# A change to a kernel

A Trainium2 kernel in Tile for eight cores. Each change is traced through the code before it is run; then its result is given, and at the end why.

## The inputs

From the reference program:

~~~python
kernel_name = 'mk_macaron_d1_jaxref_r8_d07b52'
~~~

The reference program's inputs, by name, type and shape, before any split over the cores:

~~~text
L0_attn_x: bfloat16 [4, 1024, 128]
L0_attn_w_qkv: bfloat16 [128, 384]
L0_attn_w_proj: bfloat16 [128, 128]
L0_ffn_router_w: bfloat16 [128, 14]
L0_ffn_rms_w: bfloat16 [14, 128]
L0_ffn_w1: bfloat16 [14, 128, 256]
L0_ffn_w2: bfloat16 [14, 256, 128]
L0_ffn_rms_w_s: bfloat16 [2, 128]
L0_ffn_w1_s: bfloat16 [2, 128, 256]
L0_ffn_w2_s: bfloat16 [2, 256, 128]
~~~

## The kernel

This version passes the check below.

~~~python
import math
import ml_dtypes
import numpy as np
import concourse.bass as bass
from concourse import mybir
from concourse.libnrt import PhysicalAddress, get_dma_mask_from_physical, logical_to_physical_core_id
F32 = mybir.dt.float32
BF16 = mybir.dt.bfloat16
U32 = mybir.dt.uint32
ACT = mybir.ActivationFunctionType
ALU = mybir.AluOpType
AX = mybir.AxisListType
EPS = 1e-5
RMS_EPS = 1.1920929e-07
GATE_EPS = 1e-9
NODE = 128
CHIP = 8
H, DH = 16, 8
SCALE = DH ** -0.5
def input_shard_spec():
    return {"L0_attn_x": (("core_a", "core_b"), None, None)}
def _bf(a):
    return np.asarray(a, np.float32).astype(ml_dtypes.bfloat16)
def _split3(v):
    v = np.asarray(v, np.float64)
    hi = _bf(v).astype(np.float64)
    mid = _bf(v - hi).astype(np.float64)
    lo = _bf(v - hi - mid).astype(np.float64)
    return hi, mid, lo
def _tables():
    slopes = np.array([2.0 ** (-0.5 * (i + 1)) for i in range(H)]) / SCALE
    hi, mid, lo = _split3(slopes)
    kc = np.zeros((2, 128, 8, 2, 64), np.float32)
    qc = np.zeros((2, 128, 512), np.float32)
    mk = np.zeros((2, 128, 64), np.float32)
    sc = np.zeros((128, 8), np.float32)
    u = np.arange(512)
    for par in range(2):
        tok_own = 2 * u + par
        tok_peer = 2 * u + 1 - par
        for r in range(4):
            for s, tok in enumerate((tok_own, tok_peer)):
                t2 = tok.reshape(8, 64)
                for j in range(3):
                    kc[par, 32 * r + 8 + j, :, s, :] = 8 * (t2 // 8)
                    kc[par, 32 * r + 11 + j, :, s, :] = t2 % 8
            for j in range(2):
                qc[par, 32 * r + 14 + j] = 128 * (u // 64) + 64
        w = np.arange(64)
        ktok = np.concatenate([2 * w + par, 2 * w + 1 - par])
        qtok = 2 * w + par
        mk[par] = (ktok[:, None] <= qtok[None, :])
    for g in range(4):
        for r in range(4):
            h = 4 * g + r
            for j in range(2):
                sc[32 * r + 8 + 3 * j, g] = hi[h]
                sc[32 * r + 9 + 3 * j, g] = mid[h]
                sc[32 * r + 10 + 3 * j, g] = lo[h]
                sc[32 * r + 14 + j, 4 + g] = -(hi, mid)[j][h]
    return kc.reshape(2, 128, 1024), qc, mk, sc
def kernel(tc, ins, outs):
    nc = tc.nc
    x_in = ins["L0_attn_x"]
    out = outs[0]
    kc_np, qc_np, mk_np, sc_np = _tables()
    kc_d = nc.inline_tensor(_bf(kc_np), name="kc_tab")
    qc_d = nc.inline_tensor(_bf(qc_np), name="qc_tab")
    mk_d = nc.inline_tensor(_bf(mk_np), name="mk_tab")
    sc_d = nc.inline_tensor(sc_np, name="sc_tab")
    idf_d = nc.inline_tensor(np.eye(128, dtype=np.float32), name="idf_tab")
    idb_d = nc.inline_tensor(_bf(np.eye(128)), name="idb_tab")
    misc_np = np.zeros((128, 24), np.float32)
    misc_np[:, 0:14] = np.arange(14)[None, :]
    misc_np[:, 16:20] = -0.5
    misc_d = nc.inline_tensor(misc_np, name="misc_tab")
    gd = [nc.dram_tensor("gates_dram%d" % s, [14, n], BF16) for s, n in enumerate((512, 256, 256))]
    par = nc.sync.partition_id() % 2
    with (
        tc.sbuf_pool(name="const", bufs=1) as cp,
        tc.sbuf_pool(name="big", bufs=1) as bp,
        tc.sbuf_pool(name="work", bufs=2) as wp,
        tc.sbuf_pool(name="abuf", bufs=14) as ap_,
        tc.sbuf_pool(name="gbuf", bufs=4) as gp_,
        tc.sbuf_pool(name="pbuf", bufs=6) as pp_,
        tc.psum_pool(name="pz", bufs=3) as pz,
        tc.psum_pool(name="pacc", bufs=1) as pacc,
        tc.psum_pool(name="pm", bufs=1) as pm,
    ):
        xt = bp.tile([128, 4, 128], BF16, name="xt")
        xv = x_in[0].rearrange("(t p two) d -> two p t d", two=2, p=128)
        nc.sync.dma_start(xt[:], xv[bass.ds(par, 1)].squeeze(0))
        rms_b = cp.tile([16, 128], BF16, name="rms_b")
        nc.scalar.dma_start(rms_b[0:2, :], ins["L0_ffn_rms_w_s"][:])
        nc.scalar.dma_start(rms_b[2:16, :], ins["L0_ffn_rms_w"][:])
        idb = cp.tile([128, 128], BF16, name="idb")
        nc.scalar.dma_start(idb[:], idb_d[:])
        w1 = bp.tile([128, 16, 256], BF16, name="w1")
        w2 = bp.tile([128, 16, 2, 128], BF16, name="w2")
        nc.scalar.dma_start(w1[:, 0:2], ins["L0_ffn_w1_s"][:].rearrange("e d f -> d e f"))
        misc = cp.tile([128, 24], F32, name="misc")
        nc.scalar.dma_start(misc[:], misc_d[:])
        idf = cp.tile([128, 128], F32, name="idf")
        nc.scalar.dma_start(idf[:], idf_d[:])
        nc.sync.dma_start(w1[:, 2:6], ins["L0_ffn_w1"][0:4].rearrange("e d f -> d e f"))
        rw_b = cp.tile([128, 14], BF16, name="rw_b")
        nc.scalar.dma_start(rw_b[:], ins["L0_ffn_router_w"][:])
        nc.scalar.dma_start(w2[:, 0:2], ins["L0_ffn_w2_s"][:].rearrange("e (p c) d -> p e c d", c=2))
        for a, b in ((4, 10), (10, 14)):
            nc.sync.dma_start(w1[:, 2 + a:2 + b], ins["L0_ffn_w1"][a:b].rearrange("e d f -> d e f"))
        for a, b in ((0, 4), (4, 10), (10, 14)):
            nc.sync.dma_start(w2[:, 2 + a:2 + b], ins["L0_ffn_w2"][a:b].rearrange("e (p c) d -> p e c d", c=2))
        wqkv = bp.tile([128, 3, 4, 4, 8], BF16, name="wqkv")
        nc.sync.dma_start(wqkv[:], ins["L0_attn_w_qkv"][:].rearrange("d (t g r k) -> d t g r k", t=3, g=4, r=4))
        wpj = bp.tile([128, 128], BF16, name="wpj")
        nc.sync.dma_start(wpj[:], ins["L0_attn_w_proj"][:])
        kc = bp.tile([128, 2, 512], BF16, name="kc")
        nc.sync.dma_start(kc[:], kc_d[:].rearrange("two p (s n) -> two p s n", s=2)[bass.ds(par, 1)].squeeze(0))
        qc = bp.tile([128, 512], BF16, name="qc")
        nc.sync.dma_start(qc[:], qc_d[:][bass.ds(par, 1)].squeeze(0))
        mk = cp.tile([128, 64], BF16, name="mk")
        nc.sync.dma_start(mk[:], mk_d[:][bass.ds(par, 1)].squeeze(0))
        sc = cp.tile([128, 8], F32, name="sc")
        nc.sync.dma_start(sc[:], sc_d[:])
        warm = cp.tile([128, 512], BF16, name="warm")
        nc.vector.memset(warm[:], 0.0)
        tl = cp.tile([128, 8], F32, name="tl")
        nc.vector.memset(tl[:], 0.0)
        nc.scalar.activation(tl[:], tl[:], ACT.Silu)
        def warmup(n):
            for _ in range(n):
                wz = pz.tile([128, 512], F32, name="wz", tag="z")
                nc.tensor.matmul(wz[:], warm[:, 0:128], warm[:], start=True, stop=True)
        rw32 = cp.tile([128, 14], F32, name="rw32")
        rmsT = cp.tile([128, 16], F32, name="rmsT")
        w1s = bp.tile([128, 16, 256], BF16, name="w1s")
        wqa = bp.tile([128, 2, 4, 4, 32], BF16, name="wqa")
        vaug = bp.tile([128, 8, 16, 32], BF16, name="vaug")
        hown = bp.tile([128, 2, 256], BF16, name="hown")
        hpeer = bp.tile([128, 2, 256], BF16, name="hpeer")
        kaug = [bp.tile([128, 2, 512], BF16, name="kaug%d" % g) for g in range(4)]
        qaug = [bp.tile([128, 512], BF16, name="qaug%d" % g) for g in range(4)]
        x1 = bp.tile([128, 4, 128], F32, name="x1")
        x2 = bp.tile([128, 4, 128], F32, name="x2")
        obuf = bp.tile([128, 4, 4, 2, 128], BF16, name="obuf")
        def prep_w1(e, eng):
            eng.tensor_scalar(w1s[:, e], w1[:, e], rmsT[:, e:e + 1], None, ALU.mult)
        def ln_stats(src, n):
            mv = wp.tile([128, n, 2], F32, name="mv%d" % n)
            st = wp.tile([128, n, 6], F32, name="st%d" % n)
            for t in range(n):
                nc.vector.bn_stats(st[:, t], src[:, t])
            for t in range(n):
                nc.vector.bn_aggr(mv[:, t], st[:, t])
            return mv
        class Pre:
            pass
        def g_norm(p, src, n, h32_eng):
            mv = ln_stats(src, n)
            ab = wp.tile([128, 2, n], F32, name="ab%d" % n)
            nc.vector.tensor_scalar(ab[:, 1], mv[:, :, 1], 1.0 + RMS_EPS, RMS_EPS * EPS, ALU.mult, ALU.add)
            pw = wp.tile([128, 2, n], F32, name="pw%d" % n)
            nc.gpsimd.tensor_tensor(pw[:, 1], ab[:, 1], misc[:, 16:16 + n], ALU.pow)
            nc.vector.tensor_scalar(ab[:, 0], mv[:, :, 1], EPS, None, ALU.add)
            nc.gpsimd.tensor_tensor(pw[:, 0], ab[:, 0], misc[:, 16:16 + n], ALU.pow)
            yield
            xs = wp.tile([128, n, 128], F32, name="xs%d" % n)
            for t in range(n):
                nc.vector.tensor_scalar(xs[:, t], src[:, t], mv[:, t, 0:1], pw[:, 1, t:t + 1], ALU.subtract, ALU.mult)
            yield
            tp = pm.tile([128, n, 128], F32, name="tp%d" % n, tag="m")
            for t in range(n):
                nc.tensor.transpose(tp[:, t], xs[:, t], idf[:])
            h16 = wp.tile([128, 128 * n], BF16, name="h16_%d" % n)
            p.h16 = [h16[:, 256 * i:256 * i + 256] for i in range(n // 2)]
            tpf = tp[:].rearrange("p t n -> p (t n)")
            for i in range(n // 2):
                nc.vector.tensor_copy(p.h16[i], tpf[:, 256 * i:256 * i + 256])
            p.h32 = wp.tile([128, 128 * n], F32, name="h32_%d" % n)
            if h32_eng is nc.scalar:
                nc.scalar.activation(p.h32[:], tpf, ACT.Copy)
            else:
                nc.vector.tensor_copy(p.h32[:], tpf)
            p.ir = wp.tile([128, n], F32, name="ir%d" % n)
            nc.vector.tensor_tensor(p.ir[:], pw[:, 0], ab[:, 1], ALU.mult)
            nc.vector.tensor_tensor(p.ir[:], p.ir[:], pw[:, 1], ALU.mult)
        def g_gates(p, n, dram):
            W = lambda shape, dt, name: wp.tile(shape, dt, name="%s_%d" % (name, n))
            lp = pm.tile([128, n, 14], F32, name="lp%d" % n, tag="m")
            for t in range(n):
                nc.tensor.matmul(lp[:, t], p.h32[:, 128 * t:128 * t + 128], rw32[:], start=True, stop=True)
            lg = W([128, n, 14], F32, "lg")
            nc.vector.tensor_tensor(lg[:], lp[:], p.ir[:].unsqueeze(2).to_broadcast([128, n, 14]), ALU.mult)
            m8 = W([128, n, 8], F32, "m8")
            i8 = W([128, n, 8], U32, "i8")
            for t in range(n):
                nc.vector.max(m8[:, t], lg[:, t])
            ee = W([128, n, 2, 14], F32, "ee")
            d = W([128, n, 14], F32, "d")
            nc.vector.tensor_tensor(d[:], lg[:], m8[:, :, 0:1].to_broadcast([128, n, 14]), ALU.subtract)
            for t in range(n):
                nc.vector.max_index(i8[:, t], m8[:, t], lg[:, t])
            yield
            th = W([128, n, 14], F32, "th")
            nc.scalar.activation(th[:], d[:], ACT.Tanh, scale=0.5)
            idx = W([128, n, 2], F32, "idx")
            nc.vector.tensor_copy(idx[:], i8[:, :, 0:2])
            io = misc[:, 0:14].unsqueeze(1).to_broadcast([128, n, 14])
            o1 = W([128, n, 14], F32, "o1")
            o2 = W([128, n, 14], F32, "o2")
            nc.vector.tensor_tensor(o1[:], io, idx[:, :, 0:1].to_broadcast([128, n, 14]), ALU.is_equal)
            nc.vector.tensor_tensor(o2[:], io, idx[:, :, 1:2].to_broadcast([128, n, 14]), ALU.is_equal)
            yield
            nc.vector.tensor_scalar(th[:], th[:], -1.0, 1.0, ALU.mult, ALU.add)
            nc.vector.tensor_tensor(o1[:], o1[:], o2[:], ALU.add)
            rc = W([128, n, 14], F32, "rc")
            nc.vector.reciprocal(rc[:], th[:])
            nc.vector.tensor_scalar(ee[:, :, 0], rc[:], 2.0, -1.0, ALU.mult, ALU.add)
            nc.vector.tensor_tensor(ee[:, :, 1], ee[:, :, 0], o1[:], ALU.mult)
            yield
            sm = W([128, n, 2], F32, "sm")
            nc.vector.tensor_reduce(sm[:], ee[:], AX.X, ALU.add)
            dn = W([128, n], F32, "dn")
            nc.vector.scalar_tensor_tensor(dn[:], sm[:, :, 0], GATE_EPS, sm[:, :, 1], ALU.mult, ALU.add)
            nc.vector.reciprocal(dn[:], dn[:])
            gt = W([128, n, 14], F32, "gt")
            nc.vector.tensor_tensor(gt[:], ee[:, :, 1], dn[:].unsqueeze(2).to_broadcast([128, n, 14]), ALU.mult)
            yield
            gp = pm.tile([14, n, 128], F32, name="gp%d" % n, tag="m")
            for t in range(n):
                nc.tensor.transpose(gp[:, t], gt[:, t], idf[:])
            gT = W([14, 128 * n], BF16, "gT")
            nc.vector.tensor_copy(gT[:], gp[:])
            nc.sync.dma_start(dram[:], gT[:])
            G = W([128, n // 2, 14, 256], BF16, "G")
            for i in range(n // 2):
                nc.sync.dma_start(G[:, i, 0:6], dram[0:6, 256 * i:256 * i + 256].partition_broadcast(128))
                nc.sync.dma_start(G[:, i, 6:14], dram[6:14, 256 * i:256 * i + 256].partition_broadcast(128))
            p.G = [G[:, i] for i in range(n // 2)]
        def run(*gens):
            for g in gens:
                for _ in g:
                    pass
        def new_y():
            return pacc.tile([128, 2, 2, 128], F32, name="y", tag="acc")
        def u_z(k, h16):
            z = pz.tile([128, 2, 2, 256], F32, name="z", tag="z")
            for e in range(2):
                for c in range(2):
                    nc.tensor.matmul(z[:, e, c], w1s[:, 2 * k + e, c::2], h16, start=True, stop=True)
            a = ap_.tile([128, 2, 2, 256], BF16, name="a")
            nc.scalar.activation(a[:], z[:], ACT.Silu)
            return a
        def u_gate(k, G, a, eng):
            if k == 0:
                return a
            a2 = gp_.tile([128, 2, 2, 256], BF16, name="a2")
            gv = G[:, 2 * k - 2:2 * k].unsqueeze(2).to_broadcast([128, 2, 2, 256])
            eng.tensor_tensor(a2[:], a[:], gv, ALU.mult)
            return a2
        def u_y(k, a, y, first):
            for t in range(2):
                for e in range(2):
                    for c in range(2):
                        nc.tensor.matmul(
                            y[:, t], a[:, e, c, 128 * t:128 * t + 128], w2[:, 2 * k + e, c],
                            start=(first and t == 0 and e == 0 and c == 0), stop=(k == 7 and e == 1 and c == 1),
                            skip_group_check=True,
                        )
        def g_attn_h(s):
            mv = ln_stats(x1[:, 2 * s:2 * s + 2], 2)
            va = wp.tile([128, 2], F32, name="va")
            nc.vector.tensor_scalar(va[:], mv[:, :, 1], EPS, None, ALU.add)
            rs = wp.tile([128, 2], F32, name="rs")
            nc.gpsimd.tensor_tensor(rs[:], va[:], misc[:, 16:18], ALU.pow)
            yield
            hn = wp.tile([128, 2, 128], BF16, name="hn")
            for t in range(2):
                nc.vector.tensor_scalar(hn[:, t], x1[:, 2 * s + t], mv[:, t, 0:1], rs[:, t:t + 1], ALU.subtract, ALU.mult)
            yield
            tp = pm.tile([128, 256], BF16, name="tpb", tag="m")
            for t in range(2):
                nc.tensor.transpose(tp[:, 128 * t:128 * t + 128], hn[:, t], idb[:])
            nc.vector.tensor_copy(hown[:, s], tp[:])
        def phys(logical):
            return logical_to_physical_core_id(logical, 0, trn_type="TRN2")
        def engines(src, dst, n, skip=0):
            free = get_dma_mask_from_physical(src, dst)
            got = [e for e in range(16) if free >> e & 1][skip:skip + n]
            assert len(got) == n, (src, dst, free)
            return sum(1 << e for e in got)
        def send_peer(cc, s):
            for arm in tc.SwitchCoreId([mybir.EngineType.Pool], n=NODE):
                me = arm.pa.phys
                base = arm.logical - arm.logical % CHIP
                peer = phys(base + ((arm.logical % CHIP) ^ 1))
                pa = PhysicalAddress.from_phys(peer)
                cc.remote_dma(
                    hpeer[:, s], hown[:, s], remote_sem=cc.sems[s], pid=pa.pnc, routing_id=pa.rid,
                    dma_engine_mask=engines(me, peer, 8),
                )
            cc.wait_inc(cc.sems[s], 8, acquire=[hpeer[:, s]])
        def send_root(cc, s, fin):
            for arm in tc.SwitchCoreId([mybir.EngineType.Pool], n=NODE):
                me = arm.pa.phys
                rank = arm.logical % CHIP
                root = phys(arm.logical - rank)
                pa = PhysicalAddress.from_phys(root)
                for t in range(2):
                    cc.remote_dma(
                        obuf[:, 2 * s + t, rank // 2, rank % 2], fin[:, t], remote_sem=cc.sems[2 + s], pid=pa.pnc, routing_id=pa.rid,
                        dma_engine_mask=engines(me, root, 4, 4 * t),
                    )
                if rank == 0:
                    cc.wait_inc(cc.sems[2 + s], 64, acquire=[obuf[:, 2 * s:2 * s + 2]])
        def ho(s):
            return hown[:, s].rearrange("p (a n) -> p a n", a=4)
        def hp(s):
            return hpeer[:, s].rearrange("p (a n) -> p a n", a=4)
        def do_q(s, g):
            qp = pm.tile([128, 256], F32, name="qp", tag="m")
            nc.tensor.matmul(qp[:], wqa[:, 0, g].rearrange("d r k -> d (r k)"), hown[:, s], start=True, stop=True)
            nc.vector.scalar_tensor_tensor(qaug[g][:, 256 * s:256 * s + 256], qp[:], sc[:, g:g + 1], qc[:, 256 * s:256 * s + 256], ALU.add, ALU.add)
        def do_k(s, g):
            kp = pm.tile([128, 4, 2, 64], F32, name="kp", tag="m")
            wk = wqa[:, 1, g].rearrange("d r k -> d (r k)")
            nc.tensor.matmul(kp[:, :, 0], wk, ho(s), start=True, stop=True)
            nc.tensor.matmul(kp[:, :, 1], wk, hp(s), start=True, stop=True)
            nc.vector.scalar_tensor_tensor(kaug[g][:, s], kp[:].rearrange("p a b n -> p (a b n)"), sc[:, 4 + g:5 + g], kc[:, s], ALU.add, ALU.add)
        def do_v(s):
            wv = wqkv[:, 2].rearrange("d g r k -> d (g r k)")
            vp = pm.tile([128, 4, 16, 8], F32, name="vp", tag="m")
            for i, hx in enumerate((ho(s), hp(s))):
                for b in range(4):
                    nc.tensor.matmul(vp[64 * i:64 * i + 64, b].rearrange("p h k -> p (h k)"), hx[:, b], wv, start=True, stop=True, tile_position=(0, 64 * i))
            nc.vector.tensor_copy(vaug[:, 4 * s:4 * s + 4, :, 0:8].rearrange("p b h k -> p (b h) k"), vp[:].rearrange("p b h k -> p (b h) k"))
        def g_qk(s, gs, first_v=False):
            for n, g in enumerate(gs):
                if not (s and g < 0):
                    do_k(s, g)
                yield
                if first_v and n == 0:
                    do_v(s)
                    yield
        def g_q(s, gs):
            for g in gs:
                do_q(s, g)
                yield
        def s_units(s, gs):
            b = 4 * s
            units = []
            for g in gs:
                for rp in range(2):
                    if s:
                        units.append((rp, 512, [(g, 0, 0, 256, 0), (g, 1, 0, 256, 256)], False))
                        units.append((rp, 512, [(g, 2, 0, 256, 0), (g, 3, 0, 256, 256)], False))
                    units.append((rp, 512, [
                        (g, b, 0, 256, 192), (g, b + 3, 192, 64, 0), (g, b + 2, 128, 64, 64), (g, b + 1, 64, 64, 128),
                        (g, b + 2, 192, 64, 448)], True))
            for rp in range(2):
                units.append((rp, 256, [(gs[0], b + 1, 128, 128, 0), (gs[1], b + 1, 128, 128, 128)], False))
            return units
        def attention(hooks):
            units = []
            for s in range(2):
                for gs in ((0, 1), (2, 3)):
                    us = s_units(s, gs)
                    for n, u in enumerate(us):
                        units.append((s, gs, n, len(us), u))
            accs = {}
            done = {}
            seen = set()
            pend = []
            def pv(item):
                s, gs, n, tot, (rp, wid, pieces, masked), P = item
                if (s, gs[0]) not in accs:
                    pair = pacc.tile([128, 2, 256], F32, name="acc", tag="acc")
                    for n2, g in enumerate(gs):
                        accs[(s, g)] = pair[:, n2]
                for g, kb, q0, w, o in pieces:
                    for i in range(2):
                        r = 2 * rp + i
                        nc.tensor.matmul(
                            accs[(s, g)][32 * r:32 * r + 32, q0:q0 + w], vaug[:, kb, 4 * g + r], P[:, i, o:o + w],
                            start=(s, gs, r) not in seen, stop=(n >= tot - 2),
                            tile_position=(0, 32 * r), skip_group_check=True,
                        )
                        seen.add((s, gs, r))
                if n == tot - 1:
                    for g in gs:
                        ab = wp.tile([128, 256], BF16, name="accs%d" % g)
                        nc.vector.tensor_copy(ab[:], accs[(s, g)])
                        done[(s, g)] = ab
            for i, (s, gs, n, tot, u) in enumerate(units):
                rp, wid, pieces, masked = u
                S = pz.tile([128, 2, 512], F32, name="S", tag="z")
                for g, kb, q0, w, o in pieces:
                    for j in range(2):
                        r = 2 * rp + j
                        ks = kaug[g][32 * r:32 * r + 16, kb // 4, 128 * (kb % 4):128 * (kb % 4) + 128]
                        nc.tensor.matmul(
                            S[:, j, o:o + w], ks, qaug[g][32 * r:32 * r + 16, 256 * s + q0:256 * s + q0 + w],
                            start=True, stop=True, tile_position=(32 * r, 0),
                        )
                P = pp_.tile([128, 2, 512], BF16, name="P")
                nc.scalar.activation(P[:, :, 0:wid], S[:, :, 0:wid], ACT.Exp, scale=SCALE)
                hooks(i, done)
                if masked:
                    v = P[:, :, 0:256].rearrange("p i (a n) -> p i a n", a=4)
                    nc.vector.tensor_tensor(v, v, mk[:].unsqueeze(1).unsqueeze(1).to_broadcast([128, 2, 4, 64]), ALU.mult)
                pend.append((s, gs, n, tot, u, P))
                if len(pend) > 3:
                    pv(pend.pop(0))
            while pend:
                pv(pend.pop(0))
            return done
        def g_out(s, done):
            tp = pm.tile([128, 2, 16, 32], BF16, name="otp", tag="m")
            for t in range(2):
                for g in range(4):
                    nc.tensor.transpose(tp[:, t, 4 * g:4 * g + 4].rearrange("p r k -> p (r k)"), done[(s, g)][:, 128 * t:128 * t + 128], idb[:])
            rec = wp.tile([128, 2, 16, 1], F32, name="rec")
            nc.vector.reciprocal(rec[:], tp[:, :, :, 8:9])
            o_ = wp.tile([128, 2, 16, 8], BF16, name="o_")
            nc.vector.tensor_tensor(o_[:], tp[:, :, :, 0:8], rec[:].to_broadcast([128, 2, 16, 8]), ALU.mult)
            os_ = [o_[:, 0], o_[:, 1]]
            yield
            tq = pm.tile([128, 2, 128], BF16, name="tq", tag="m")
            for t in range(2):
                nc.tensor.transpose(tq[:, t], os_[t].rearrange("p h k -> p (h k)"), idb[:])
            oT = wp.tile([128, 2, 128], BF16, name="oT")
            nc.vector.tensor_copy(oT[:], tq[:])
            yield
            pp = pm.tile([128, 2, 128], F32, name="pp", tag="m")
            for t in range(2):
                nc.tensor.matmul(pp[:, t], oT[:, t], wpj[:], start=True, stop=True)
            nc.vector.tensor_tensor(x2[:, 2 * s:2 * s + 2], pp[:], x1[:, 2 * s:2 * s + 2], ALU.add)
            yield
        def chain(*gens):
            for g in gens:
                yield from g
        nc.gpsimd.memset(obuf[:], 0.0)
        ov = out[:].rearrange("b (t p q) d -> p t b (q d)", t=4, q=2)
        ENG = {mybir.EngineType.Activation, mybir.EngineType.PE, mybir.EngineType.DVE}
        with tc.collective(
            replica_groups=[list(range(8))], shared_outs=[hpeer[:], obuf[:]], sems=4,
        ) as cc:
            p = Pre()
            with tc.manual_schedule(engines=ENG):
                warmup(8)
                rmp = pm.tile([128, 16], BF16, name="rmp", tag="m")
                nc.tensor.transpose(rmp[:], rms_b[:], idb[0:16, 0:16])
                warmup(5)
                nc.vector.tensor_copy(rmsT[:], rmp[:])
                for e in range(4):
                    nc.scalar.activation(w1s[:, e], w1[:, e], ACT.Copy, scale=rmsT[:, e:e + 1])
                nn = g_norm(p, xt, 4, nc.scalar)
                next(nn)
                run(nn)
                a = {}
                seq = [(s, k) for s in range(2) for k in range(8)]
                def z_next():
                    s, k = seq[len(a)]
                    a[(s, k)] = u_z(k, p.h16[s])
                z_next()
                nc.vector.tensor_copy(rw32[:], rw_b[:])
                gg = g_gates(p, 4, gd[0])
                next(gg)
                z_next()
                for e in range(4, 8):
                    prep_w1(e, nc.vector)
                for e in range(8, 16):
                    prep_w1(e, nc.gpsimd)
                next(gg)
                z_next()
                run(gg)
                y = [None, None]
                def y_one(s, k):
                    if k == 0:
                        y[s] = yy[:, s]
                    eng = nc.vector
                    u_y(k, u_gate(k, None if k == 0 else p.G[s], a[(s, k)], eng), y[s], (s, k) == (0, 0))
                yy = new_y()
                z_next()
                y_one(0, 0)
                while len(a) < 10:
                    z_next()
                y_one(1, 0)
                for k in range(1, 8):
                    y_one(0, k)
                    if len(a) < 16:
                        z_next()
                nc.gpsimd.memset(wqa[:], 0.0)
                for t in range(2):
                    nc.gpsimd.tensor_copy(wqa[:, t, :, :, 0:8], wqkv[:, t])
                hA = g_attn_h(0)
                nc.vector.scalar_tensor_tensor(x1[:, 0:2], y[0], 0.5, xt[:, 0:2], ALU.mult, ALU.add)
                y_one(1, 1)
                next(hA)
                y_one(1, 2)
                next(hA)
                y_one(1, 3)
                run(hA)
            send_peer(cc, 0)
            with tc.manual_schedule(engines=ENG):
                nc.gpsimd.memset(vaug[:], 1.0)
                for k in range(4, 8):
                    y_one(1, k)
                    do_q(0, k - 4)
                nc.vector.scalar_tensor_tensor(x1[:, 2:4], y[1], 0.5, xt[:, 2:4], ALU.mult, ALU.add)
                hB = g_attn_h(1)
                next(hB)
                do_k(0, 0)
                next(hB)
                do_v(0)
                run(hB)
                do_k(0, 1)
            send_peer(cc, 1)
            with tc.manual_schedule(engines=ENG):
                p0, p1 = Pre(), Pre()
                state = {}
                def hooks(i, done):
                    if i < 2:
                        do_k(0, 2 + i)
                    elif 3 <= i < 7:
                        do_q(1, i - 3)
                    elif i == 8:
                        do_v(1)
                    elif 9 <= i < 13:
                        do_k(1, i - 9)
                    elif i == 16:
                        state["f"] = chain(g_out(0, done), g_norm(p0, x2[:, 0:2], 2, nc.vector), g_gates(p0, 2, gd[1]))
                    if "f" in state:
                        next(state["f"], None)
                done = attention(hooks)
                run(state["f"])
                f = chain(g_out(1, done), g_norm(p1, x2[:, 2:4], 2, nc.vector), g_gates(p1, 2, gd[2]))
                fin = [wp.tile([128, 2, 128], BF16, name="fin") for _ in range(2)]
                y2 = new_y()
                P2 = (p0, p1)
                held = []
                def flush(item):
                    s, k, a_ = item
                    G = None if k == 0 else P2[s].G[0]
                    u_y(k, u_gate(k, G, a_, nc.vector), y2[:, s], (s, k) == (0, 0))
                    if k == 7:
                        nc.vector.scalar_tensor_tensor(fin[s][:], y2[:, s], 0.5, x2[:, 2 * s:2 * s + 2], ALU.mult, ALU.add)
                for n, (s, k) in enumerate(seq):
                    held.append((s, k, u_z(k, P2[s].h16[0])))
                    next(f, None)
                    if n < 8:
                        lag = 2
                    else:
                        lag = min(n - 6, 5)
                    while len(held) > lag:
                        flush(held.pop(0))
                    if n < 8:
                        next(f, None)
                while held:
                    flush(held.pop(0))
            for s in range(2):
                send_root(cc, s, fin[s])
                for t in range(2 * s, 2 * s + 2):
                    nc.sync.dma_start(ov[:, t], obuf[:, t].rearrange("p b q d -> p b (q d)"))
~~~

## The check

Each version is built for the chip and then run in the instruction-level simulator with its race detector on. The run must end, and the outputs must be finite and agree with the reference within bounds. A version can fail by a data race, a semaphore race, a deadlock, NaN or inf, wrong values, a read of memory that it has not written, or a refusal by the build. The simulator fills memory that was never written with NaN and refuses most reads of bytes that still belong to an earlier tile. Tile gives a tile its slot at its first write; tiles of one tag take their slots in the order in which the code first writes them, while other ready work may be reordered; a deadlock over slots is found when the kernel is built. The race detector takes semaphore waits and drains, with what follows from them, as order. Queue order serves between TensorE's matmuls and transposes, except in the row-tile case below; on another engine it does not order a compute instruction's write after an earlier compute instruction's read, whatever the distance. It also counts as data races, when nothing orders them, two engines on one PSUM bank and 32-partition quadrant, reads included; two matmuls from different row tiles of one tiling mode into one bank and quadrant; and two Pool instructions in which different Q7 cores both read or both write the same 16 partitions, the cores being counted from each operand's start partition. A wait on an engine's compute instruction covers its earlier compute instructions. Most reads of SBUF or PSUM bytes last written under another tensor's name are refused, padding included.

## Change 1, to the kernel above

~~~diff
--- before.py
+++ after.py
@@ -74,7 +74,6 @@
     misc_np[:, 0:14] = np.arange(14)[None, :]
     misc_np[:, 16:20] = -0.5
     misc_d = nc.inline_tensor(misc_np, name="misc_tab")
-    gd = [nc.dram_tensor("gates_dram%d" % s, [14, n], BF16) for s, n in enumerate((512, 256, 256))]
     par = nc.sync.partition_id() % 2
     with (
         tc.sbuf_pool(name="const", bufs=1) as cp,
@@ -82,11 +81,20 @@
         tc.sbuf_pool(name="work", bufs=2) as wp,
         tc.sbuf_pool(name="abuf", bufs=14) as ap_,
         tc.sbuf_pool(name="gbuf", bufs=4) as gp_,
-        tc.sbuf_pool(name="pbuf", bufs=6) as pp_,
+        tc.sbuf_pool(name="pbuf", bufs=10) as pp_,
         tc.psum_pool(name="pz", bufs=3) as pz,
         tc.psum_pool(name="pacc", bufs=1) as pacc,
         tc.psum_pool(name="pm", bufs=1) as pm,
     ):
+        tl = cp.tile([128, 8], F32, name="tl")
+        nc.vector.memset(tl[:], 0.0)
+        nc.scalar.activation(tl[:], tl[:], ACT.Silu)
+        warm = cp.tile([128, 512], BF16, name="warm")
+        nc.vector.memset(warm[:], 0.0)
+        vaug = bp.tile([128, 8, 16, 32], BF16, name="vaug")
+        nc.gpsimd.memset(vaug[:], 1.0)
+        obuf = bp.tile([128, 4, 4, 2, 128], BF16, name="obuf")
+        nc.vector.memset(obuf[:], 0.0)
         xt = bp.tile([128, 4, 128], BF16, name="xt")
         xv = x_in[0].rearrange("(t p two) d -> two p t d", two=2, p=128)
         nc.sync.dma_start(xt[:], xv[bass.ds(par, 1)].squeeze(0))
@@ -95,25 +103,23 @@
         nc.scalar.dma_start(rms_b[2:16, :], ins["L0_ffn_rms_w"][:])
         idb = cp.tile([128, 128], BF16, name="idb")
         nc.scalar.dma_start(idb[:], idb_d[:])
+        misc = cp.tile([128, 24], F32, name="misc")
+        nc.sync.dma_start(misc[:], misc_d[:])
         w1 = bp.tile([128, 16, 256], BF16, name="w1")
         w2 = bp.tile([128, 16, 2, 128], BF16, name="w2")
         nc.scalar.dma_start(w1[:, 0:2], ins["L0_ffn_w1_s"][:].rearrange("e d f -> d e f"))
-        misc = cp.tile([128, 24], F32, name="misc")
-        nc.scalar.dma_start(misc[:], misc_d[:])
+        nc.sync.dma_start(w1[:, 2:6], ins["L0_ffn_w1"][0:4].rearrange("e d f -> d e f"))
         idf = cp.tile([128, 128], F32, name="idf")
         nc.scalar.dma_start(idf[:], idf_d[:])
-        nc.sync.dma_start(w1[:, 2:6], ins["L0_ffn_w1"][0:4].rearrange("e d f -> d e f"))
         rw_b = cp.tile([128, 14], BF16, name="rw_b")
         nc.scalar.dma_start(rw_b[:], ins["L0_ffn_router_w"][:])
-        nc.scalar.dma_start(w2[:, 0:2], ins["L0_ffn_w2_s"][:].rearrange("e (p c) d -> p e c d", c=2))
         for a, b in ((4, 10), (10, 14)):
             nc.sync.dma_start(w1[:, 2 + a:2 + b], ins["L0_ffn_w1"][a:b].rearrange("e d f -> d e f"))
+        nc.scalar.dma_start(w2[:, 0:2], ins["L0_ffn_w2_s"][:].rearrange("e (p c) d -> p e c d", c=2))
         for a, b in ((0, 4), (4, 10), (10, 14)):
             nc.sync.dma_start(w2[:, 2 + a:2 + b], ins["L0_ffn_w2"][a:b].rearrange("e (p c) d -> p e c d", c=2))
         wqkv = bp.tile([128, 3, 4, 4, 8], BF16, name="wqkv")
         nc.sync.dma_start(wqkv[:], ins["L0_attn_w_qkv"][:].rearrange("d (t g r k) -> d t g r k", t=3, g=4, r=4))
-        wpj = bp.tile([128, 128], BF16, name="wpj")
-        nc.sync.dma_start(wpj[:], ins["L0_attn_w_proj"][:])
         kc = bp.tile([128, 2, 512], BF16, name="kc")
         nc.sync.dma_start(kc[:], kc_d[:].rearrange("two p (s n) -> two p s n", s=2)[bass.ds(par, 1)].squeeze(0))
         qc = bp.tile([128, 512], BF16, name="qc")
@@ -122,27 +128,21 @@
         nc.sync.dma_start(mk[:], mk_d[:][bass.ds(par, 1)].squeeze(0))
         sc = cp.tile([128, 8], F32, name="sc")
         nc.sync.dma_start(sc[:], sc_d[:])
-        warm = cp.tile([128, 512], BF16, name="warm")
-        nc.vector.memset(warm[:], 0.0)
-        tl = cp.tile([128, 8], F32, name="tl")
-        nc.vector.memset(tl[:], 0.0)
-        nc.scalar.activation(tl[:], tl[:], ACT.Silu)
+        wpj = bp.tile([128, 128], BF16, name="wpj")
+        nc.sync.dma_start(wpj[:], ins["L0_attn_w_proj"][:])
         def warmup(n):
             for _ in range(n):
                 wz = pz.tile([128, 512], F32, name="wz", tag="z")
                 nc.tensor.matmul(wz[:], warm[:, 0:128], warm[:], start=True, stop=True)
-        rw32 = cp.tile([128, 14], F32, name="rw32")
         rmsT = cp.tile([128, 16], F32, name="rmsT")
         w1s = bp.tile([128, 16, 256], BF16, name="w1s")
         wqa = bp.tile([128, 2, 4, 4, 32], BF16, name="wqa")
-        vaug = bp.tile([128, 8, 16, 32], BF16, name="vaug")
         hown = bp.tile([128, 2, 256], BF16, name="hown")
         hpeer = bp.tile([128, 2, 256], BF16, name="hpeer")
         kaug = [bp.tile([128, 2, 512], BF16, name="kaug%d" % g) for g in range(4)]
         qaug = [bp.tile([128, 512], BF16, name="qaug%d" % g) for g in range(4)]
         x1 = bp.tile([128, 4, 128], F32, name="x1")
         x2 = bp.tile([128, 4, 128], F32, name="x2")
-        obuf = bp.tile([128, 4, 4, 2, 128], BF16, name="obuf")
         def prep_w1(e, eng):
             eng.tensor_scalar(w1s[:, e], w1[:, e], rmsT[:, e:e + 1], None, ALU.mult)
         def ln_stats(src, n):
@@ -155,7 +155,7 @@
             return mv
         class Pre:
             pass
-        def g_norm(p, src, n, h32_eng):
+        def g_norm(p, src, n):
             mv = ln_stats(src, n)
             ab = wp.tile([128, 2, n], F32, name="ab%d" % n)
             nc.vector.tensor_scalar(ab[:, 1], mv[:, :, 1], 1.0 + RMS_EPS, RMS_EPS * EPS, ALU.mult, ALU.add)
@@ -176,19 +176,20 @@
             tpf = tp[:].rearrange("p t n -> p (t n)")
             for i in range(n // 2):
                 nc.vector.tensor_copy(p.h16[i], tpf[:, 256 * i:256 * i + 256])
-            p.h32 = wp.tile([128, 128 * n], F32, name="h32_%d" % n)
-            if h32_eng is nc.scalar:
-                nc.scalar.activation(p.h32[:], tpf, ACT.Copy)
-            else:
-                nc.vector.tensor_copy(p.h32[:], tpf)
+            p.n = n
+            p.hi = h16
+            p.lo = wp.tile([128, 128 * n], BF16, name="lo%d" % n)
+            nc.vector.tensor_tensor(p.lo[:], tpf, h16[:], ALU.subtract)
             p.ir = wp.tile([128, n], F32, name="ir%d" % n)
             nc.vector.tensor_tensor(p.ir[:], pw[:, 0], ab[:, 1], ALU.mult)
             nc.vector.tensor_tensor(p.ir[:], p.ir[:], pw[:, 1], ALU.mult)
-        def g_gates(p, n, dram):
+        def g_gates(p):
+            n = p.n
             W = lambda shape, dt, name: wp.tile(shape, dt, name="%s_%d" % (name, n))
             lp = pm.tile([128, n, 14], F32, name="lp%d" % n, tag="m")
             for t in range(n):
-                nc.tensor.matmul(lp[:, t], p.h32[:, 128 * t:128 * t + 128], rw32[:], start=True, stop=True)
+                nc.tensor.matmul(lp[:, t], p.hi[:, 128 * t:128 * t + 128], rw_b[:], start=True, stop=False)
+                nc.tensor.matmul(lp[:, t], p.lo[:, 128 * t:128 * t + 128], rw_b[:], start=False, stop=True)
             lg = W([128, n, 14], F32, "lg")
             nc.vector.tensor_tensor(lg[:], lp[:], p.ir[:].unsqueeze(2).to_broadcast([128, n, 14]), ALU.mult)
             m8 = W([128, n, 8], F32, "m8")
@@ -223,26 +224,13 @@
             dn = W([128, n], F32, "dn")
             nc.vector.scalar_tensor_tensor(dn[:], sm[:, :, 0], GATE_EPS, sm[:, :, 1], ALU.mult, ALU.add)
             nc.vector.reciprocal(dn[:], dn[:])
-            gt = W([128, n, 14], F32, "gt")
-            nc.vector.tensor_tensor(gt[:], ee[:, :, 1], dn[:].unsqueeze(2).to_broadcast([128, n, 14]), ALU.mult)
-            yield
-            gp = pm.tile([14, n, 128], F32, name="gp%d" % n, tag="m")
-            for t in range(n):
-                nc.tensor.transpose(gp[:, t], gt[:, t], idf[:])
-            gT = W([14, 128 * n], BF16, "gT")
-            nc.vector.tensor_copy(gT[:], gp[:])
-            nc.sync.dma_start(dram[:], gT[:])
-            G = W([128, n // 2, 14, 256], BF16, "G")
-            for i in range(n // 2):
-                nc.sync.dma_start(G[:, i, 0:6], dram[0:6, 256 * i:256 * i + 256].partition_broadcast(128))
-                nc.sync.dma_start(G[:, i, 6:14], dram[6:14, 256 * i:256 * i + 256].partition_broadcast(128))
-            p.G = [G[:, i] for i in range(n // 2)]
+            p.gt = W([128, n, 16], F32, "gt")
+            nc.vector.memset(p.gt[:, :, 0:2], 0.5)
+            nc.vector.scalar_tensor_tensor(p.gt[:, :, 2:16], ee[:, :, 1], 0.5, dn[:].unsqueeze(2).to_broadcast([128, n, 14]), ALU.mult, ALU.mult)
         def run(*gens):
             for g in gens:
                 for _ in g:
                     pass
-        def new_y():
-            return pacc.tile([128, 2, 2, 128], F32, name="y", tag="acc")
         def u_z(k, h16):
             z = pz.tile([128, 2, 2, 256], F32, name="z", tag="z")
             for e in range(2):
@@ -251,22 +239,27 @@
             a = ap_.tile([128, 2, 2, 256], BF16, name="a")
             nc.scalar.activation(a[:], z[:], ACT.Silu)
             return a
-        def u_gate(k, G, a, eng):
-            if k == 0:
-                return a
-            a2 = gp_.tile([128, 2, 2, 256], BF16, name="a2")
-            gv = G[:, 2 * k - 2:2 * k].unsqueeze(2).to_broadcast([128, 2, 2, 256])
-            eng.tensor_tensor(a2[:], a[:], gv, ALU.mult)
-            return a2
-        def u_y(k, a, y, first):
+        flip = [0]
+        def u_ye(k, a):
+            pool, tag = ((pacc, "acc"), (pm, "m"))[flip[0] % 2]
+            flip[0] += 1
+            ye = pool.tile([128, 2, 2, 128], F32, name="ye", tag=tag)
             for t in range(2):
                 for e in range(2):
                     for c in range(2):
                         nc.tensor.matmul(
-                            y[:, t], a[:, e, c, 128 * t:128 * t + 128], w2[:, 2 * k + e, c],
-                            start=(first and t == 0 and e == 0 and c == 0), stop=(k == 7 and e == 1 and c == 1),
-                            skip_group_check=True,
+                            ye[:, t, e], a[:, e, c, 128 * t:128 * t + 128], w2[:, 2 * k + e, c],
+                            start=(t == 0 and e == 0 and c == 0), stop=(c == 1), skip_group_check=True,
                         )
+            return ye
+        def u_prod(k, ye, gt, acc):
+            gv = gt[:, :, 2 * k:2 * k + 2].unsqueeze(3).to_broadcast([128, 2, 2, 128])
+            if k == 0:
+                nc.vector.tensor_tensor(acc[:], ye[:], gv, ALU.mult)
+            else:
+                pr = gp_.tile([128, 2, 2, 128], F32, name="pr")
+                nc.vector.tensor_tensor(pr[:], ye[:], gv, ALU.mult)
+                nc.gpsimd.tensor_tensor(acc[:], acc[:], pr[:], ALU.add)
         def g_attn_h(s):
             mv = ln_stats(x1[:, 2 * s:2 * s + 2], 2)
             va = wp.tile([128, 2], F32, name="va")
@@ -350,15 +343,13 @@
             b = 4 * s
             units = []
             for g in gs:
-                for rp in range(2):
-                    if s:
-                        units.append((rp, 512, [(g, 0, 0, 256, 0), (g, 1, 0, 256, 256)], False))
-                        units.append((rp, 512, [(g, 2, 0, 256, 0), (g, 3, 0, 256, 256)], False))
-                    units.append((rp, 512, [
-                        (g, b, 0, 256, 192), (g, b + 3, 192, 64, 0), (g, b + 2, 128, 64, 64), (g, b + 1, 64, 64, 128),
-                        (g, b + 2, 192, 64, 448)], True))
-            for rp in range(2):
-                units.append((rp, 256, [(gs[0], b + 1, 128, 128, 0), (gs[1], b + 1, 128, 128, 128)], False))
+                if s:
+                    units.append((512, [(g, 0, 0, 256, 0), (g, 1, 0, 256, 256)], False))
+                    units.append((512, [(g, 2, 0, 256, 0), (g, 3, 0, 256, 256)], False))
+                units.append((512, [
+                    (g, b, 0, 256, 192), (g, b + 3, 192, 64, 0), (g, b + 2, 128, 64, 64), (g, b + 1, 64, 64, 128),
+                    (g, b + 2, 192, 64, 448)], True))
+            units.append((256, [(gs[0], b + 1, 128, 128, 0), (gs[1], b + 1, 128, 128, 128)], False))
             return units
         def attention(hooks):
             units = []
@@ -372,17 +363,16 @@
             seen = set()
             pend = []
             def pv(item):
-                s, gs, n, tot, (rp, wid, pieces, masked), P = item
+                s, gs, n, tot, (wid, pieces, masked), P = item
                 if (s, gs[0]) not in accs:
                     pair = pacc.tile([128, 2, 256], F32, name="acc", tag="acc")
                     for n2, g in enumerate(gs):
                         accs[(s, g)] = pair[:, n2]
                 for g, kb, q0, w, o in pieces:
-                    for i in range(2):
-                        r = 2 * rp + i
+                    for r in range(4):
                         nc.tensor.matmul(
-                            accs[(s, g)][32 * r:32 * r + 32, q0:q0 + w], vaug[:, kb, 4 * g + r], P[:, i, o:o + w],
-                            start=(s, gs, r) not in seen, stop=(n >= tot - 2),
+                            accs[(s, g)][32 * r:32 * r + 32, q0:q0 + w], vaug[:, kb, 4 * g + r], P[r // 2][:, r % 2, o:o + w],
+                            start=(s, gs, r) not in seen, stop=(n == tot - 1),
                             tile_position=(0, 32 * r), skip_group_check=True,
                         )
                         seen.add((s, gs, r))
@@ -392,24 +382,24 @@
                         nc.vector.tensor_copy(ab[:], accs[(s, g)])
                         done[(s, g)] = ab
             for i, (s, gs, n, tot, u) in enumerate(units):
-                rp, wid, pieces, masked = u
-                S = pz.tile([128, 2, 512], F32, name="S", tag="z")
+                wid, pieces, masked = u
+                S = [pz.tile([128, 2, 512], F32, name="S", tag="z") for _ in range(2)]
                 for g, kb, q0, w, o in pieces:
-                    for j in range(2):
-                        r = 2 * rp + j
+                    for r in range(4):
                         ks = kaug[g][32 * r:32 * r + 16, kb // 4, 128 * (kb % 4):128 * (kb % 4) + 128]
                         nc.tensor.matmul(
-                            S[:, j, o:o + w], ks, qaug[g][32 * r:32 * r + 16, 256 * s + q0:256 * s + q0 + w],
+                            S[r // 2][:, r % 2, o:o + w], ks, qaug[g][32 * r:32 * r + 16, 256 * s + q0:256 * s + q0 + w],
                             start=True, stop=True, tile_position=(32 * r, 0),
                         )
-                P = pp_.tile([128, 2, 512], BF16, name="P")
-                nc.scalar.activation(P[:, :, 0:wid], S[:, :, 0:wid], ACT.Exp, scale=SCALE)
-                hooks(i, done)
-                if masked:
-                    v = P[:, :, 0:256].rearrange("p i (a n) -> p i a n", a=4)
-                    nc.vector.tensor_tensor(v, v, mk[:].unsqueeze(1).unsqueeze(1).to_broadcast([128, 2, 4, 64]), ALU.mult)
+                P = [pp_.tile([128, 2, 512], BF16, name="P") for _ in range(2)]
+                for j in range(2):
+                    nc.scalar.activation(P[j][:, :, 0:wid], S[j][:, :, 0:wid], ACT.Exp, scale=SCALE)
+                    hooks(2 * i + j, done)
+                    if masked:
+                        v = P[j][:, :, 0:256].rearrange("p i (a n) -> p i a n", a=4)
+                        nc.vector.tensor_tensor(v, v, mk[:].unsqueeze(1).unsqueeze(1).to_broadcast([128, 2, 4, 64]), ALU.mult)
                 pend.append((s, gs, n, tot, u, P))
-                if len(pend) > 3:
+                if len(pend) > 2:
                     pv(pend.pop(0))
             while pend:
                 pv(pend.pop(0))
@@ -439,13 +429,16 @@
         def chain(*gens):
             for g in gens:
                 yield from g
-        nc.gpsimd.memset(obuf[:], 0.0)
         ov = out[:].rearrange("b (t p q) d -> p t b (q d)", t=4, q=2)
-        ENG = {mybir.EngineType.Activation, mybir.EngineType.PE, mybir.EngineType.DVE}
+        ENG = {mybir.EngineType.Activation, mybir.EngineType.PE, mybir.EngineType.DVE, mybir.EngineType.Pool}
         with tc.collective(
             replica_groups=[list(range(8))], shared_outs=[hpeer[:], obuf[:]], sems=4,
         ) as cc:
             p = Pre()
+            accA = bp.tile([128, 2, 2, 128], F32, name="accA")
+            accB = bp.tile([128, 2, 2, 128], F32, name="accB")
+            accF = [accA, accB]
+            seq = [(s, k) for s in range(2) for k in range(8)]
             with tc.manual_schedule(engines=ENG):
                 warmup(8)
                 rmp = pm.tile([128, 16], BF16, name="rmp", tag="m")
@@ -454,60 +447,65 @@
                 nc.vector.tensor_copy(rmsT[:], rmp[:])
                 for e in range(4):
                     nc.scalar.activation(w1s[:, e], w1[:, e], ACT.Copy, scale=rmsT[:, e:e + 1])
-                nn = g_norm(p, xt, 4, nc.scalar)
+                nn = g_norm(p, xt, 4)
                 next(nn)
+                prep_w1(4, nc.vector)
+                prep_w1(5, nc.vector)
                 run(nn)
-                a = {}
-                seq = [(s, k) for s in range(2) for k in range(8)]
+                a = []
                 def z_next():
                     s, k = seq[len(a)]
-                    a[(s, k)] = u_z(k, p.h16[s])
+                    a.append(u_z(k, p.h16[s]))
                 z_next()
-                nc.vector.tensor_copy(rw32[:], rw_b[:])
-                gg = g_gates(p, 4, gd[0])
+                gg = g_gates(p)
                 next(gg)
                 z_next()
-                for e in range(4, 8):
-                    prep_w1(e, nc.vector)
+                prep_w1(6, nc.vector)
+                prep_w1(7, nc.vector)
                 for e in range(8, 16):
                     prep_w1(e, nc.gpsimd)
-                next(gg)
-                z_next()
-                run(gg)
-                y = [None, None]
-                def y_one(s, k):
-                    if k == 0:
-                        y[s] = yy[:, s]
-                    eng = nc.vector
-                    u_y(k, u_gate(k, None if k == 0 else p.G[s], a[(s, k)], eng), y[s], (s, k) == (0, 0))
-                yy = new_y()
-                z_next()
-                y_one(0, 0)
-                while len(a) < 10:
-                    z_next()
-                y_one(1, 0)
-                for k in range(1, 8):
-                    y_one(0, k)
-                    if len(a) < 16:
-                        z_next()
                 nc.gpsimd.memset(wqa[:], 0.0)
                 for t in range(2):
                     nc.gpsimd.tensor_copy(wqa[:, t, :, :, 0:8], wqkv[:, t])
+                z_next()
+                run(gg)
+                for _ in range(4):
+                    z_next()
+                ye = {}
+                def do_ye(n):
+                    ye[n] = u_ye(seq[n][1], a[n])
+                def do_prod(n):
+                    s, k = seq[n]
+                    u_prod(k, ye[n], p.gt[:, 2 * s:2 * s + 2], accF[s])
+                def step(n):
+                    lead = max(2, int(7 - n / 3))
+                    if n + 1 < 16:
+                        do_ye(n + 1)
+                    do_prod(n)
+                    while len(a) < min(16, n + 1 + lead):
+                        z_next()
+                do_ye(0)
+                for n in range(9):
+                    step(n)
+                def fold(s, xin, dst):
+                    nc.vector.tensor_tensor(dst, accF[s][:, :, 0], accF[s][:, :, 1], ALU.add)
+                    nc.vector.tensor_tensor(dst, dst, xin, ALU.add)
+                fold(0, xt[:, 0:2], x1[:, 0:2])
                 hA = g_attn_h(0)
-                nc.vector.scalar_tensor_tensor(x1[:, 0:2], y[0], 0.5, xt[:, 0:2], ALU.mult, ALU.add)
-                y_one(1, 1)
                 next(hA)
-                y_one(1, 2)
+                step(9)
+                step(10)
                 next(hA)
-                y_one(1, 3)
+                step(11)
                 run(hA)
             send_peer(cc, 0)
             with tc.manual_schedule(engines=ENG):
-                nc.gpsimd.memset(vaug[:], 1.0)
-                for k in range(4, 8):
-                    y_one(1, k)
-                    do_q(0, k - 4)
-                nc.vector.scalar_tensor_tensor(x1[:, 2:4], y[1], 0.5, xt[:, 2:4], ALU.mult, ALU.add)
+                for n in range(12, 16):
+                    step(n)
+                    if n % 2:
+                        do_q(0, n - 13)
+                        do_q(0, n - 12)
+                fold(1, xt[:, 2:4], x1[:, 2:4])
                 hB = g_attn_h(1)
                 next(hB)
                 do_k(0, 0)
@@ -528,36 +526,44 @@
                         do_v(1)
                     elif 9 <= i < 13:
                         do_k(1, i - 9)
-                    elif i == 16:
-                        state["f"] = chain(g_out(0, done), g_norm(p0, x2[:, 0:2], 2, nc.vector), g_gates(p0, 2, gd[1]))
+                    elif i == 18:
+                        state["f"] = chain(g_out(0, done), g_norm(p0, x2[:, 0:2], 2), g_gates(p0))
                     if "f" in state:
                         next(state["f"], None)
                 done = attention(hooks)
                 run(state["f"])
-                f = chain(g_out(1, done), g_norm(p1, x2[:, 2:4], 2, nc.vector), g_gates(p1, 2, gd[2]))
+                f = chain(g_out(1, done), g_norm(p1, x2[:, 2:4], 2), g_gates(p1))
                 fin = [wp.tile([128, 2, 128], BF16, name="fin") for _ in range(2)]
-                y2 = new_y()
                 P2 = (p0, p1)
                 held = []
-                def flush(item):
-                    s, k, a_ = item
-                    G = None if k == 0 else P2[s].G[0]
-                    u_y(k, u_gate(k, G, a_, nc.vector), y2[:, s], (s, k) == (0, 0))
+                ys = []
+                def fprod(item):
+                    s, k, ye_ = item
+                    u_prod(k, ye_, P2[s].gt, accF[s])
                     if k == 7:
-                        nc.vector.scalar_tensor_tensor(fin[s][:], y2[:, s], 0.5, x2[:, 2 * s:2 * s + 2], ALU.mult, ALU.add)
+                        t_ = wp.tile([128, 2, 128], F32, name="ft")
+                        nc.vector.tensor_tensor(t_[:], accF[s][:, :, 0], accF[s][:, :, 1], ALU.add)
+                        nc.vector.tensor_tensor(fin[s][:], t_[:], x2[:, 2 * s:2 * s + 2], ALU.add)
                 for n, (s, k) in enumerate(seq):
+                    if n == 8:
+                        run(f)
                     held.append((s, k, u_z(k, P2[s].h16[0])))
-                    next(f, None)
-                    if n < 8:
-                        lag = 2
-                    else:
-                        lag = min(n - 6, 5)
-                    while len(held) > lag:
-                        flush(held.pop(0))
-                    if n < 8:
+                    while len(held) > 2:
+                        s_, k_, a_ = held.pop(0)
+                        ys.append((s_, k_, u_ye(k_, a_)))
+                        if len(ys) > 1:
+                            fprod(ys.pop(0))
+                    if not ys or (flip[0] - 1) % 2 == 0:
+                        next(f, None)
+                        next(f, None)
                         next(f, None)
                 while held:
-                    flush(held.pop(0))
+                    s_, k_, a_ = held.pop(0)
+                    ys.append((s_, k_, u_ye(k_, a_)))
+                    if len(ys) > 1:
+                        fprod(ys.pop(0))
+                while ys:
+                    fprod(ys.pop(0))
             for s in range(2):
                 send_root(cc, s, fin[s])
                 for t in range(2 * s, 2 * s + 2):
~~~

### Trace

1. The hunks in order.
- The `gd` DRAM tensors go, and with them the gate write and broadcast reads.
- `pbuf` goes from 6 to 10 buffers.
- `tl`, `warm`, `vaug` (Pool memset) and `obuf` (now a DVE memset) move to the top; `misc`, `w2` and `wpj` loads move.
- `rw32` and `h32` go; `p.hi`/`p.lo` in bf16 feed two matmuls per t into `lp`.
- `gt` becomes [128,n,16] with 0.5 in columns 0:2; the transpose, `gT` and `G` go.
- `u_gate`/`u_y` become `u_ye` (tags "acc" and "m" in turn by `flip`) and `u_prod` (DVE product, Pool add into `accA`/`accB`).
- Attention units handle four heads, with two S and two P tiles each; hook indices become `2 * i + j`.
- `Pool` joins `ENG`; the first, second and final sections are rewritten.

2. Space. PSUM: pz holds 3 tiles of [128,2,512] F32, 4 KiB each, so 6 banks; pacc 1; pm 1; total 8. `ye` is 2*2*128*4 = 2048 bytes, exactly one bank. SBUF: pbuf grows 8 KiB and accA/accB add 4 KiB, while `G_4` frees 2 x 14336 bytes, `G_2` 2 x 7168, and `h32` more. Use shrinks.

3. Values of the new gating. Formerly x1 = 0.5*y + xt, with shared experts at weight 1 and routed ones at their gate. Now columns 0:2 hold 0.5 and columns 2:16 hold ee*0.5*dn. `gt[:, :, 2 * k:2 * k + 2]` for k=1 gives columns 2:4, routed experts 0 and 1, matching `w2[:, 2:4]`. The partition of `ye[:, t, e]` is the token, as in `gt`. For s=1 `p.gt[:, 2:4]` matches h16 columns 256:512. Scaling after w2 is linear, so the sums agree.

4. Written-bits in `ye`. Only (t,e,c)=(0,0,0) has start; the Trainium skill's PSUM page says this clears the bits of the whole bank over the written quadrants. The other three [t,e] column groups find clear bits at c=0 and overwrite, then add at c=1. In `lp`, t=1's start clears t=0's bits after that group has finished; data stays. Both are sound.

5. Router precision. `p.lo` is tpf minus its bf16 rounding, so hi+lo keeps about 16 to 17 bits. `rw_b` is the same bf16 data that `rw32` copied. Logit error is near 1e-5, so a top-2 flip is rare. `tensor_tensor(p.lo[:], tpf, h16[:], ...)` has one PSUM input; legal.

6. Can slot order on "m" and "acc" deadlock in the first section? `ye(n)` is in pacc for even n and pm for odd n. `step(n)` writes ye(n+1), then reads ye(n); ye(n+1) needs only prod(n-1), issued one step before. Other pm users: `tpb` in `run(hA)` follows step(11), where ye(12) (pacc) is outstanding and prod(11) has released pm. `do_q(0,0)` and `do_q(0,1)` follow step(13): ye(14) is in pacc. `do_q(0,2)` and `(0,3)` follow step(15): nothing is outstanding. Closed by `if n % 2`.

7. Are `a` entries present? Before `do_ye(0)` there are 1+1+1+4 = 7. step(0) has lead 7 and fills to 8. step(8) has lead int(7-2.67)=4, to 13. Lead never falls below 2, so step(n-1) leaves at least n+2 entries and a[n+1] exists. Live tiles stay under 14. k=7 is produced in step(0), after Pool's prep of 14 and 15.

8. `fold(0, ...)` after step(8): prod(7), the last for s=0, is issued in step(7). Its Pool add writes accA and DVE reads it; Tile tracks that pair. step(8) touches only accB. fold(1) follows step(15).

9. Attention units. s=0: 3 per gs, 6 units; s=1: 7 per gs, 14; hooks 0..39. kaug[2] is needed by unit 3, and is written at hook 0 of unit 0. do_q(1,g) sits at hooks 3..6, before unit 6. do_k(1,0) at hook 9 is in unit 4; kaug[0][:,1] is first used in unit 8. do_v(1) at hook 8 precedes pv of unit 8. Unit 5's pv runs at the end of unit 7 (pend of 3 pops one), so `done[(0, g)]` is complete before hook 18.

10. Row tiles in S. r=0,1 use S[0]'s two banks and r=2,3 use S[1]'s, each bank 512 F32 columns. So no two row tiles share a bank within a unit. On reuse, unit 1 takes slots 2 and 0; slot 0 changes from r=0,1 to r=2,3, with the exp of unit 0 between as the slot's release. The 256-wide unit is written and read on 0:256 only.

11. PV. The first piece of a gs spans q 0:256 and issues start for r=0..3, each clearing its own quadrant; g=1 then overwrites on clear bits. All column tiles have row position 0, so no cross-row-tile write arises. P: at most three units live, six of ten slots. The copy to `accs` comes at n == tot-1, after the last matmul.

12. Final section: can `run(f)` at n==8 meet an outstanding `ye` in pm? flip starts at 16. n=2..7 make six `ye`; the last has index 21, odd, in pm, and its product comes later on DVE. A pm write there would wait for ever. Count f: g_out has 3 yields, g_norm 2, g_gates 3 (one was removed), so nine `next` calls finish it. n=0 and n=1 give three each since ys is empty; n=2 has flip 17, (17-1)%2==0, three more. Nine calls end f in n=2, before the first pm `ye` at n=3. `run(f)` is then empty, so the suspicion dies.

13. accF reuse: k=0 in the final section overwrites accA after fold(0) read it, both on DVE; Tile records the WAR and long wait chains separate them. `gt_2` and `h16_2` have two slots for p0 and p1, both kept.

14. Pool in program order: pow for g_norm, prep 8..15, wqa, then adds. No Pool instruction precedes something it needs. After send_peer(0), Pool's wait depends on the peer's send, which precedes that peer's own wait; no cycle. Pool operands all start at partition 0 and are in SBUF, so cores keep their own partitions. `pr` is written by DVE from PSUM; Pool never reads PSUM.

15. Moved memsets: `vaug` is written by Pool before do_v writes columns 0:8, and columns 8:32 stay one. `obuf` is zeroed by DVE before `tc.collective` lists it in shared_outs; how the entry waits is not printed, but the tile access is recorded ahead of it.

16. Operands: `gv` is three free dims with step 0 innermost; `ye` is the only PSUM input.

17. Nothing found fails. The riskiest new access is the pm sharing between `ye` and the f chain, closed by the nine `next` calls within n=0..2 and by `(flip[0] - 1) % 2 == 0`. Residual risk lies in Pool under the manual schedule and the obuf entry wait. The forecast is a pass.

Verdict before the run: it passes the check (chance of passing: 82 in 100).

### Result

The version passed the check.

## Why change 1 passed

A near version deadlocked:

~~~text
concourse.bass_interp.DeadlockException: Deadlock detected!
Tile qp_742 (needed by I-743, InstMatmult from kernel.py::315) is waiting for a slot of tag 'm' of pool 'pm' (bufs=1); all of that tag's slots are held by ye_723.
If the tiles on a line above must be live at the same time, raise bufs= for their tag or give some of them another tag.
Core 0, ins I-744, InstTensorScalarPtr from kernel.py::316 deadlocked waiting for instruction I-743, InstMatmult from kernel.py::315 to complete in instruction I-744
Core 0, ins I-746, InstMatmult from kernel.py::250 deadlocked waiting for instruction I-743, InstMatmult from kernel.py::315 to start in instruction I-746
[cut]
~~~

From that version to this one:

~~~diff
--- before.py
+++ after.py
@@ -503,5 +503,7 @@
                 for n in range(12, 16):
                     step(n)
-                    do_q(0, n - 12)
+                    if n % 2:
+                        do_q(0, n - 13)
+                        do_q(0, n - 12)
                 fold(1, xt[:, 2:4], x1[:, 2:4])
                 hB = g_attn_h(1)
@@ -547,5 +549,4 @@
                         run(f)
                     held.append((s, k, u_z(k, P2[s].h16[0])))
-                    next(f, None)
                     while len(held) > 2:
                         s_, k_, a_ = held.pop(0)
@@ -553,5 +554,8 @@
                         if len(ys) > 1:
                             fprod(ys.pop(0))
-                    next(f, None)
+                    if not ys or (flip[0] - 1) % 2 == 0:
+                        next(f, None)
+                        next(f, None)
+                        next(f, None)
                 while held:
                     s_, k_, a_ = held.pop(0)
~~~

The easiest place to break is the second section, where `do_q` needs the single slot of tag "m" while `u_ye` alternates between pacc and pm.

`step(n)` issues `do_ye(n + 1)` before `do_prod(n)`, so after it only ye(n+1) is unread. Odd-numbered ye tiles sit in pm. After step(12) that is ye(13), whose reader, the product in step(13), is issued later.

The near version called `do_q(0, n - 12)` right there. The message names `qp_742` waiting for tag 'm' held by `ye_723`, which is ye(13), the only pm tile unread after step(12). I-744, the scalar_tensor_tensor of `do_q`, waits on I-743. The DVE product that would free the slot is issued after I-744, and the manual schedule covers DVE. I-746, the first matmul of ye(14), waits behind I-743 on the PE.

`if n % 2` moves the calls to after step(13), where ye(14) is in pacc, and after step(15), where nothing is outstanding. Each pair of q tiles then passes through pm in turn.

The message gives the deciding fact: tag 'm' has one slot (bufs=1), and `ye_723` still holds it. Tile frees a slot only after all accesses of its tile. The code supplies the order. `run(hA)` after step(11) is safe in the same way, with ye(12) in pacc.

On a chip. No chip run of this version is shown, and a pass in the simulator leaves that open.

The trace in hindsight. The forecast was right. Step 6 decided it: it found the tile outstanding at `tpb` and at each `do_q` and closed on `if n % 2`, the line the near run bears out. Step 17 ranked the `f` chain as riskiest instead; the near run broke at `do_q`.

Step 14 is false in "Pool's wait depends on the peer's send": `cc.wait_inc` is called without `block_collective=True`, so it executes nothing and holds no engine; later accesses of `hpeer[:, s]` wait for the count.

Step 15 left open how the collective's entry waits, which nothing printed shows, and step 5's "a top-2 flip is rare" was an estimate. The pass settles both for this check's inputs in the simulator only.

To carry over. When a new PSUM tile alternates between pools and shares a bufs=1 tag with older tiles, list at each older use which new tile is still unread, and check that its reader is issued before the engine that would block.
